# A change to a kernel

A Trainium2 kernel in raw Bass. Each change is traced through the code before it is run; then its result is given, and at the end why.

## The inputs

From the reference program:

~~~python
kernel_name = 'mk_conv_seq_d2_conv_nhwc768_r2_0c302d'
_drawn_inputs = setup_inputs
def setup_inputs(seed: int=0):
    np.random.seed(seed)
    _w = jnp.asarray
    def _rec_inputs():
        import jax
        import jax.numpy as jnp
        _gk = jax.random.key(seed)
        x = -2.692e-05 + 0.9999 * jax.random.normal(jax.random.fold_in(_gk, 1), (4, 45, 90, 384), jnp.float32)
        return x
    x = _rec_inputs()
    def _L0_conv_setup():
        import jax, jax.numpy as jnp
        import numpy as np
        NUM_BLOCKS = 8
        BLOCK = 48
        FACTOR = 1
        LAM = 0.01
        FRAC = 1.0
        SCALE = 0.02
        def _softshrink(v, lam):
            return jnp.where(v > lam, v - lam, jnp.where(v < -lam, v + lam, 0.0))
        key = jax.random.key(seed)
        k1, k2, k3, k4, k5 = jax.random.split(key, 5)
        B, H, W, C = (4, 45, 90, 384)
        x = jax.random.normal(k1, (B, H, W, C), jnp.float32)
        w1 = SCALE * jax.random.normal(k2, (2, NUM_BLOCKS, BLOCK, BLOCK * FACTOR), jnp.float32)
        b1 = SCALE * jax.random.normal(k3, (2, NUM_BLOCKS, BLOCK * FACTOR), jnp.float32)
        w2 = SCALE * jax.random.normal(k4, (2, NUM_BLOCKS, BLOCK * FACTOR, BLOCK), jnp.float32)
        b2 = SCALE * jax.random.normal(k5, (2, NUM_BLOCKS, BLOCK), jnp.float32)
        return {'x': x, 'w1': w1, 'b1': b1, 'w2': w2, 'b2': b2}
    _L0_conv_all = _L0_conv_setup()
    _L0_conv_in = {k: v for k, v in _L0_conv_all.items() if k in ('w1', 'b1', 'w2', 'b2')}
    del _L0_conv_all
    def _L1_conv_setup():
        import jax, jax.numpy as jnp
        import numpy as np
        NUM_BLOCKS = 8
        SPARSITY = 0.01
        HARD_FRAC = 1.0
        HSF = 1
        SCALE = 0.02
        def _softshrink(v, lam):
            return jnp.sign(v) * jnp.maximum(jnp.abs(v) - lam, 0.0)
        key = jax.random.key(seed)
        ks = jax.random.split(key, 5)
        B, H, W, C = (4, 45, 90, 384)
        nb, bs = (NUM_BLOCKS, C // NUM_BLOCKS)
        x = jax.random.normal(ks[0], (B, H, W, C), jnp.float32)
        w1 = SCALE * jax.random.normal(ks[1], (2, nb, bs, bs * HSF), jnp.float32)
        b1 = SCALE * jax.random.normal(ks[2], (2, nb, bs * HSF), jnp.float32)
        w2 = SCALE * jax.random.normal(ks[3], (2, nb, bs * HSF, bs), jnp.float32)
        b2 = SCALE * jax.random.normal(ks[4], (2, nb, bs), jnp.float32)
        return {'x': x, 'w1': w1, 'b1': b1, 'w2': w2, 'b2': b2}
    _L1_conv_all = _L1_conv_setup()
    _L1_conv_in = {k: v for k, v in _L1_conv_all.items() if k in ('w1', 'b1', 'w2', 'b2')}
    del _L1_conv_all
    return {'x': x, 'L0_conv_w1': _L0_conv_in['w1'], 'L0_conv_b1': _L0_conv_in['b1'], 'L0_conv_w2': _L0_conv_in['w2'], 'L0_conv_b2': _L0_conv_in['b2'], 'L1_conv_w1': _L1_conv_in['w1'], 'L1_conv_b1': _L1_conv_in['b1'], 'L1_conv_w2': _L1_conv_in['w2'], 'L1_conv_b2': _L1_conv_in['b2']}
def setup_inputs(seed=0):
    import zlib
    import numpy as np
    out = dict(_drawn_inputs(seed))
    spreads = {}
    factors = {'L0_conv_w1': 8.0,
     'L0_conv_b1': 8.0,
     'L0_conv_w2': 8.0,
     'L0_conv_b2': 8.0,
     'L1_conv_w1': 4.64,
     'L1_conv_b1': 8.0,
     'L1_conv_w2': 3.845,
     'L1_conv_b2': 3.753}
    for name, (base, spread) in spreads.items():
        noise = np.random.default_rng([zlib.crc32(name.encode()), seed]).standard_normal(out[name].shape)
        drawn = base * np.exp(spread * noise) if base else spread * noise
        out[name] = jnp.asarray(drawn.astype(out[name].dtype))
    for name, factor in factors.items():
        out[name] = (out[name] * factor).astype(out[name].dtype)
    return out
~~~

## The kernel

This version passes the check below.

~~~python
from contextlib import ExitStack
import numpy as np
import concourse.bass as bass
from concourse import mybir
F32 = mybir.dt.float32
ALU = mybir.AluOpType
ACT = mybir.ActivationFunctionType
B, H, W, C = 4, 45, 90, 384
KW, KWP = 23, 24
BS, NBLK = 48, 8
LAM = 0.01
HALVES = 2
HC = C // HALVES
TASKS = B * HALVES
STEP = 4
STEPS = -(-KW // STEP)
NSTEPS = TASKS * STEPS
GROUPS = -(-H // 4)
XCH = 8
NXC = -(-H // XCH)
IMGS, FS, BT, JR = 3, 4, 3, 3
LAST_POOL = (1, 4, 7, 10)
JSETS = [(0, 3), (3, 6), (6, 9), (9, 11), (11, 12)]
KH = [0] + [k for j in range(1, H // 2 + 1) for k in (j, H - j)]
def constants():
    norm = 1 / np.sqrt(H * W)
    w, kw, h, kh = np.arange(W), np.arange(KWP), np.arange(H), np.array(KH)
    parts = {}
    def put(name, rows, *at):
        full = np.zeros((128, rows.shape[1]))
        for a in at or (0,):
            full[a:a + rows.shape[0]] = rows
        parts[name] = full
    aw = 2 * np.pi * (np.outer(w, kw) % W) / W
    live = kw < KW
    put("w_fwd", np.concatenate([np.cos(aw) * live, -np.sin(aw) * live, np.zeros((W, 64 - 2 * KWP))], 1))
    ah = 2 * np.pi * (np.outer(h, kh) % H) / H
    co, si = np.cos(ah) * norm, np.sin(ah) * norm
    put("h_fwd", np.stack([np.concatenate([co, -si], 1), np.concatenate([si, co], 1)], 1).reshape(2 * H, 2 * H))
    put("h_inv_re", -np.concatenate([co.T, si.T], 1), 0, 64)
    put("h_inv_im", -np.concatenate([-si.T, co.T], 1), 0, 64)
    weight = np.where(kw == 0, 1.0, 2.0)[:KW, None]
    ai = aw.T[:KW]
    rows = np.stack([np.cos(ai) * weight, -np.sin(ai) * weight], 1).reshape(2 * KW, W)
    put("w_inv", np.concatenate([rows, np.zeros((2 * KW, 128 - W))], 1), 0, 64)
    put("ident", np.eye(128))
    sign = np.ones((128, 1))
    sign[BS:2 * BS] = -1
    put("sign", sign)
    lam = np.zeros((128, 1))
    lam[[BS, 64 + BS]] = LAM
    put("lam", lam)
    at, where = 0, {}
    for name, a in parts.items():
        where[name] = (at, a.shape[1])
        at += a.shape[1]
    return np.concatenate(list(parts.values()), 1).astype(np.float32), where
WCOLS = {"w10": HALVES * 2 * 64, "w20": HALVES * 2 * 64, "w1": 2 * HALVES * 2 * (2 * BS + 1), "w21": NBLK * 2 * BS,
         "bias0": HALVES * 2, "bias1": NBLK}
def weights(l0_w1, l0_b1, l0_w2, l0_b2, l1_w1, l1_b1, l1_w2, l1_b2):
    w = {n: np.zeros((128, m), np.float32) for n, m in WCOLS.items()}
    w10, w20 = w["w10"].reshape(128, HALVES, 2, 64), w["w20"].reshape(128, HALVES, 2, 64)
    w1, w21 = w["w1"].reshape(128, 2, HALVES * 2, 2 * BS + 1), w["w21"].reshape(128, NBLK, 2 * BS)
    bias0 = w["bias0"].reshape(128, HALVES, 2)
    bias0[:], w["bias1"][:] = 1.0, 1.0
    for n in range(NBLK):
        f, q, ab = n // 4, n // 2 % 2, n % 2
        w10[64 * ab:64 * ab + BS, f, q, 0:BS] = l0_w1[0, n]
        w20[64 * q:64 * q + BS, f, ab, 0:BS] = l0_w2[0, n]
        w20[64 * q + BS, f, ab, 0:BS] = l0_b2[0, n]
        bias0[64 * q:64 * q + BS, f, ab] = l0_b1[0, n]
        for i in range(2):
            w21[2 * BS, n, i * BS:(i + 1) * BS] = l1_b2[i, n]
            w["bias1"][i * BS:(i + 1) * BS, n] = l1_b1[i, n]
            for o in range(2):
                w1[64 * ab:64 * ab + BS, i, n // 2, o * BS:(o + 1) * BS] = l1_w1[i ^ o, n]
                w21[i * BS:(i + 1) * BS, n, o * BS:(o + 1) * BS] = l1_w2[i ^ o, n]
    return np.concatenate(list(w.values()), 1)
def kws(g):
    return min(STEP, KW - STEP * (g % STEPS))
def schedule():
    order = [("fwd", 0, g) for g in range(GROUPS)]
    order += [("load", 0), ("load", 1), ("a", 0), ("x", 0)]
    fwd, inv = [[] for _ in range(NSTEPS + 2)], [[] for _ in range(NSTEPS + 2)]
    for s in range(NSTEPS):
        t, i = divmod(s, STEPS)
        if 1 <= i < 4 and t + 1 < TASKS:
            fwd[s] = [("fwd", t + 1, 4 * (i - 1) + k) for k in range(4)]
        if i >= 3 and 0 < t < TASKS - 1:
            inv[s] = [("inv", t - 1, 3 * (i - 3) + k) for k in range(3)]
        if i == 0 and t > 1:
            inv[s] = [("inv", t - 2, 9 + k) for k in range(3)]
    held = [("inv", TASKS - 2, g) for g in range(GROUPS)]
    for s, n in ((NSTEPS - 2, 2), (NSTEPS - 1, 2), (NSTEPS, 3)):
        inv[s], held = held[:n], held[n:]
    for s in range(NSTEPS + 2):
        t, i = divmod(s, STEPS)
        if s + 2 < NSTEPS:
            order.append(("load", s + 2))
        if 0 < s <= NSTEPS:
            order.append(("c1", s - 1))
        order += inv[s][0:1]
        if s > 1:
            order.append(("e", s - 2))
        order += inv[s][1:2]
        if s < NSTEPS:
            order.append(("c0", s))
        if 0 < s <= NSTEPS:
            order.append(("d1", s - 1))
        if s < NSTEPS:
            order.append(("d0", s))
        if s < 3:
            order.append(("x", 2 * s + 1))
        order += fwd[s][0:2]
        if s + 1 < NSTEPS:
            order.append(("a", s + 1))
        if i == 2 and 0 < t < TASKS:
            order += [("rows", t - 1, j) for j in range(JR)]
        order += fwd[s][2:4]
        if s < 2:
            order.append(("x", 2 * s + 2))
        if 0 < s <= NSTEPS:
            order.append(("t", s - 1))
        order += inv[s][2:3]
    order += held
    order += [("rows", TASKS - 1, j) for j in range(JR)]
    order += [("inv", TASKS - 1, g) for g in range(GROUPS)]
    return order
def spectral_layers(nc, x, wts, const, out, where):
    ctx = ExitStack()
    with ctx:
        sb = lambda name, shape: ctx.enter_context(nc.sbuf_tensor(name, shape, F32))
        sem = lambda name: ctx.enter_context(nc.semaphore(name))
        scr_f = [nc.dram_tensor(f"scr_f{t}", (H, 2, KWP, HC), F32, kind="Internal").ap() for t in range(TASKS)]
        scr_i = [nc.dram_tensor(f"scr_i{t}", (KWP, 2, H, HC), F32, kind="Internal").ap() for t in range(TASKS)]
        img = [sb(f"img{k}", [128, H, HC]) for k in range(IMGS)]
        cst = sb("cst", [128, const.shape[1]])
        K = {n: cst[:, a:a + m] for n, (a, m) in where.items()}
        wt = sb("wt", [128, sum(WCOLS.values())])
        at, V = 0, {}
        for n, m in WCOLS.items():
            V[n] = wt[:, at:at + m]
            at += m
        w10 = [V["w10"].rearrange("p (f q o) -> p f q o", f=HALVES, q=2), sb("w10_neg", [128, HALVES, 2, 64])]
        w20 = V["w20"].rearrange("p (f q o) -> p f q o", f=HALVES, q=2)
        w1 = V["w1"].rearrange("p (r n o) -> p r n o", r=2, n=HALVES * 2)
        w21 = V["w21"].rearrange("p (n o) -> p n o", n=NBLK)
        bias0, bias1 = V["bias0"].rearrange("p (f q) -> p f q", f=HALVES), V["bias1"]
        fs = [sb(f"fs{k}", [128, 2 * HC]) for k in range(FS)]
        bt = [sb(f"bt{k}", [128, STEP * HC + 16]) for k in range(BT)]
        xs = [sb(f"xs{k}", [128, 2, STEP, 2 * H]) for k in range(2)]
        o10 = sb("o10", [128, 2, STEP * H])
        p0 = sb("p0", [128, 2, STEP * H])
        ev = sb("ev", [128, 2, H])
        nt = [sb(f"nt{k}", [128, 2, STEP, 64]) for k in range(2)]
        o11 = sb("o11", [128, 4, STEP, 64])
        p1 = sb("p1", [128, 2, 2 * HC])
        ns = sb("ns", [128, 2, 4, 2, BS])
        et = [sb(f"et{k}", [128, STEP, HC]) for k in range(2)]
        jr = [sb(f"jr{k}", [128, 3, 2 * HC]) for k in range(JR)]
        ps = ctx.enter_context(nc.psum_tensor("ps", [128, 8, 512], F32))
        P0, P1, P2, P3 = 0, 2, 4, 6
        c_ld = sem("const_loaded")
        w_ld = sem("weights_loaded")
        y_last = sem("y_of_last_task_stored")
        i_act, i_pool = sem("last_inv_copied_act"), sem("last_inv_added_pool")
        w_ok = sem("weights_ready")
        pads = sem("pads_cleared")
        x_clr = [sem(f"x{k}_spare_rows_cleared") for k in range(IMGS)]
        x_odd = sem("x0_odd_chunks_spare_rows_cleared")
        j_clr = sem("inverse_rows_spare_cleared")
        x_ld = [[sem(f"x{k}_{c}_loaded") for c in range(NXC)] for k in range(IMGS)]
        x_first = [[sem(f"x{k}_{c}_first_loaded") for c in range(NXC)] for k in range(2)]
        y_st = [[sem(f"y{k}_{c}_stored") for c in range(NXC)] for k in range(IMGS)]
        f_mm, f_cp = sem("fwd_product"), sem("fwd_copied")
        f_st = [sem(f"f{k}_stored") for k in range(FS)]
        b_ld = [sem(f"b{k}_loaded") for k in range(BT)]
        a_mm, a_act, a_dve = sem("a_product"), sem("a_copied_act"), sem("a_copied_dve")
        c0_mm, c0_act, c0_dve = sem("c0_product"), sem("c0_relu_act"), sem("c0_relu_dve")
        d0_mm, d0_p, d0_ss, d0_ev, d0_sym, re_ok = (sem("d0_product"), sem("d0_clipped"), sem("d0_shrunk"), sem("d0_kw0_shrunk"),
                                                  sem("d0_kw0_even"), sem("re_added"))
        c1_mm, c1_act, c1_dve = sem("c1_product"), sem("c1_relu_act"), sem("c1_relu_dve")
        d1_mm, d1_p, d1_ss = sem("d1_product"), sem("d1_clipped"), sem("d1_shrunk")
        t_mm, t_add = sem("t_product"), sem("t_added")
        e_mm, e_act, e_dve = sem("e_product"), sem("e_copied_act"), sem("e_copied_dve")
        e_st = [sem(f"e{k}_stored") for k in range(2)]
        j_ld = [sem(f"j{k}_loaded") for k in range(JR)]
        i_mm, i_add = sem("inv_product"), sem("inv_added")
        order = schedule()
        NT = NSTEPS
        jset = {g: j for j, (a, b) in enumerate(JSETS) for g in range(a, b)}
        def bank_of(t, j):
            n = t * len(JSETS) + j
            return n % JR, n // JR
        def set_dmas(j):
            return 1 if JSETS[j][0] == GROUPS - 1 else 2
        def rows_landed(t, j):
            k, _ = bank_of(t, j)
            n = t * len(JSETS) + j
            return sum(16 * set_dmas(m % len(JSETS)) for m in range(k, n + 1, JR))
        def f_dmas(g):
            return 1 if g == GROUPS - 1 else 2
        def f_stored(t, g):
            n = t * GROUPS + g
            return sum(16 * f_dmas(m % GROUPS) for m in range(n % FS, n + 1, FS))
        def hrows(g):
            return 4 * g, min(4 * g + 4, H)
        def x_loaded(t, c):
            k, used = t % IMGS, t // IMGS
            if k < 2:
                return (x_ld[k][c], 16 * used) if used else (x_first[k][c], 16)
            return x_ld[k][c], 16 * (used + 1)
        def last_added(g):
            if g in LAST_POOL:
                return i_pool, LAST_POOL.index(g) + 1
            return i_add, (TASKS - 1) * GROUPS + len([m for m in range(g + 1) if m not in LAST_POOL])
        def block_no(t, n):
            return 4 * (t % HALVES) + n
        block = ctx.enter_context(nc.Block())
        @block.sync
        def _(sp):
            sp.dma_start(cst[:, :], const).then_inc(c_ld, 16)
            for kind, *what in order:
                if kind == "fwd":
                    t, g = what
                    n, (h0, h1) = t * GROUPS + g, hrows(g)
                    k = n % FS
                    sp.wait_ge(f_cp, n + 1)
                    for r in range(f_dmas(g)):
                        a, b = h0 + 2 * r, min(h0 + 2 * r + 2, h1)
                        sp.dma_start(scr_f[t][a:b].rearrange("h e k c -> (e k) h c"),
                                     fs[k][64 * r:64 * r + 2 * KWP, 0:(b - a) * HC].rearrange("q (h c) -> q h c", c=HC)).then_inc(f_st[k], 16)
                if kind == "load":
                    s, = what
                    t, i = divmod(s, STEPS)
                    if i == 0:
                        for g in range(GROUPS - FS, GROUPS):
                            sp.wait_ge(f_st[(t * GROUPS + g) % FS], f_stored(t, g))
                    if s < BT:
                        sp.wait_ge(pads, 1 + s)
                    if s >= BT:
                        sp.wait_ge(a_mm, 2 * (s - BT + 1))
                    rows = scr_f[t].rearrange("h e k c -> (h e) k c")[:, STEP * i:STEP * i + kws(s), :]
                    sp.dma_start(bt[s % BT][0:2 * H, 0:kws(s) * HC].rearrange("p (k c) -> p k c", c=HC), rows).then_inc(b_ld[s % BT], 16)
                if kind == "e":
                    s, = what
                    t, i = divmod(s, STEPS)
                    sp.wait_ge(e_act, s + 1)
                    sp.wait_ge(e_dve, s + 1)
                    sp.dma_start(scr_i[t][STEP * i:STEP * i + STEP].rearrange("k e h c -> (e h) k c"),
                                 et[s % 2][0:2 * H, :, :]).then_inc(e_st[s % 2], 16)
                if kind == "rows" or (kind == "inv" and what[1] in (2, 5)):
                    t, j = what if kind == "rows" else (what[0], jset[what[1]] + JR)
                    k, used = bank_of(t, j)
                    if j == 0:
                        for e in range(2):
                            sp.wait_ge(e_st[(t * STEPS + STEPS - 1 - e) % 2], 16 * ((t * STEPS + STEPS - 1 - e) // 2 + 1))
                    if not used:
                        sp.wait_ge(j_clr, j + 1)
                    if used:
                        m = t * len(JSETS) + j - JR
                        sp.wait_ge(i_mm, m // len(JSETS) * GROUPS + JSETS[m % len(JSETS)][1])
                    g0, g1 = JSETS[j]
                    rows = scr_i[t].rearrange("k e h c -> (k e) h c")
                    if g0 == GROUPS - 1:
                        sp.dma_start(jr[k][0:2 * KWP, 0, 0:HC], rows[:, 4 * g0, :]).then_inc(j_ld[k], 16)
                    else:
                        four = rows[:, 4 * g0:4 * g1, :].rearrange("q (g r s) c -> q g r (s c)", r=2, s=2)
                        for r in range(2):
                            sp.dma_start(jr[k][64 * r:64 * r + 2 * KWP, 0:g1 - g0, :], four[:, :, r, :]).then_inc(j_ld[k], 16)
                if kind == "inv" and what[0] == TASKS - 1:
                    g, (h0, h1), (b, f) = what[1], hrows(what[1]), divmod(TASKS - 1, HALVES)
                    sp.wait_ge(*last_added(g))
                    sp.dma_start(out[b, h0:h1, :, f * HC:(f + 1) * HC].rearrange("h w c -> w h c"), img[(TASKS - 1) % IMGS][0:W, h0:h1, :]).then_inc(y_last, 16)
            sp.wait_ge(y_last, 16 * GROUPS)
        @block.gpsimd
        def _(pool):
            for c in range(1, NXC, 2):
                nc.gpsimd.memset(img[0][64:128, c * XCH:min(c * XCH + XCH, H), :], 0.0).then_inc(x_odd, 1)
            pool.wait_ge(x_odd, NXC // 2)
            for t in bt:
                nc.gpsimd.memset(t[:], 0.0).then_inc(pads, 1)
            for t in (o11, *nt, ns):
                nc.gpsimd.memset(t[:], 0.0).then_inc(pads, 1)
            pool.wait_ge(pads, 7)
            for k in (1, 2):
                nc.gpsimd.memset(img[k][64:128, :, :], 0.0).then_inc(x_clr[k], 1)
                pool.wait_ge(x_clr[k], 1)
            def refill(t, c):
                k, t1 = t % IMGS, t + IMGS
                if t1 < TASKS:
                    r0, r1 = c * XCH, min(c * XCH + XCH, H)
                    b, f = divmod(t1, HALVES)
                    pool.wait_ge(y_st[k][c], 16 * (t // IMGS + 1))
                    pool.dma_start(img[k][0:W, r0:r1, :], x[b, r0:r1, :, f * HC:(f + 1) * HC].rearrange("h w c -> w h c")).then_inc(x_ld[k][c], 16)
            for kind, *what in order:
                if kind == "d0":
                    s, = what
                    pool.wait_ge(a_act, s + 1)
                    pool.wait_ge(a_dve, s + 1)
                    pool.wait_ge(d0_ss, 2 * s + 2)
                    pool.wait_ge(d0_sym, 2 * (s // STEPS + 1))
                    re = xs[s % 2][:, :, 0:kws(s), 0:H]
                    nc.gpsimd.tensor_tensor(re, re, nt[s % 2][:, :, 0:kws(s), 0:H], ALU.subtract).then_inc(re_ok, 1)
                    if s < NXC:
                        r0, r1 = s * XCH, min(s * XCH + XCH, H)
                        pool.dma_start(img[2][0:W, r0:r1, :], x[1, r0:r1, :, 0:HC].rearrange("h w c -> w h c")).then_inc(x_ld[2][s], 16)
                if kind == "inv" and what[0] < TASKS - 1 and (what[1] % 2 == 1 or what[1] == GROUPS - 1):
                    t, g = what
                    c, k, (b, f) = g // 2, t % IMGS, divmod(t, HALVES)
                    r0, r1 = c * XCH, min(c * XCH + XCH, H)
                    pool.wait_ge(i_add, t * GROUPS + g + 1)
                    pool.dma_start(out[b, r0:r1, :, f * HC:(f + 1) * HC].rearrange("h w c -> w h c"), img[k][0:W, r0:r1, :]).then_inc(y_st[k][c], 16)
                    if c > 0:
                        refill(t, c - 1)
                if kind == "inv" and what[0] == TASKS - 1 and what[1] in LAST_POOL:
                    t, g = what
                    n, (h0, h1) = LAST_POOL.index(g), hrows(g)
                    pool.wait_ge(i_act, n + 1)
                    y = img[t % IMGS][0:W, h0:h1, :].rearrange("p (r s) c -> p r (s c)", r=2)
                    nc.gpsimd.tensor_tensor(y, p1[0:W], y, ALU.add).then_inc(i_pool, 1)
                if kind == "load" and what[0] % STEPS == 3 and what[0] // STEPS >= 2:
                    refill(what[0] // STEPS - 2, NXC - 1)
            for t in range(TASKS - IMGS, TASKS - 1):
                for c in range(NXC):
                    pool.wait_ge(y_st[t % IMGS][c], 16 * (t // IMGS + 1))
        @block.scalar
        def _(act):
            for c in range(NXC):
                r0, r1 = c * XCH, min(c * XCH + XCH, H)
                act.wait_ge(x_odd if c % 2 else x_clr[0], c // 2 + 1)
                act.dma_start(img[0][0:W, r0:r1, :], x[0, r0:r1, :, 0:HC].rearrange("h w c -> w h c")).then_inc(x_first[0][c], 16)
            act.dma_start(wt[:, :], wts).then_inc(w_ld, 16)
            for kind, *what in order:
                if kind == "fwd" and what[0] > 0:
                    t, g = what
                    n, (h0, h1) = t * GROUPS + g, hrows(g)
                    k, rows, cols = n % FS, (112, 2 * KWP)[g == GROUPS - 1], min(2, h1 - h0) * HC
                    if n >= FS:
                        act.wait_ge(f_st[k], f_stored((n - FS) // GROUPS, (n - FS) % GROUPS))
                    act.wait_ge(f_mm, n + 1)
                    nc.scalar.activation(fs[k][0:rows, 0:cols], ps[0:rows, P3 + g % 2, 0:cols], ACT.Copy).then_inc(f_cp, 1)
                if kind == "x":
                    c, = what
                    r0, r1 = c * XCH, min(c * XCH + XCH, H)
                    act.wait_ge(x_clr[1], 1)
                    act.dma_start(img[1][0:W, r0:r1, :], x[0, r0:r1, :, HC:2 * HC].rearrange("h w c -> w h c")).then_inc(x_first[1][c], 16)
                if kind == "a":
                    s, = what
                    act.wait_ge(a_mm, 2 * s + 1)
                    nc.scalar.activation(xs[s % 2][:, 0, 0:kws(s), :], ps[:, P0, 0:kws(s) * 2 * H].rearrange("p (k m) -> p k m", m=2 * H), ACT.Copy).then_inc(a_act, 1)
                if kind == "c0":
                    s, = what
                    if s == 0:
                        act.wait_ge(w_ld, 16)
                    act.wait_ge(c0_mm, s + 1)
                    nc.scalar.activation(o10[:, 0, 0:kws(s) * H], ps[:, P1, 0:kws(s) * H], ACT.Relu,
                                         bias=bias0[:, s // STEPS % HALVES, 0:1]).then_inc(c0_act, 1)
                if kind == "d0":
                    s, = what
                    act.wait_ge(d0_mm, s + 1)
                    nc.scalar.activation(p0[:, :, 0:kws(s) * H], ps[:, P1:P1 + 2, 0:kws(s) * H], ACT.Relu).then_inc(d0_p, 1)
                if kind == "c1":
                    s, = what
                    n = kws(s) * H
                    for q in range(2):
                        b = block_no(s // STEPS, 2 * q)
                        act.wait_ge(c1_mm, 2 * s + 2)
                        nc.scalar.activation(o11[0:2 * BS + 1, 2 * q, 0:kws(s), 0:H],
                                             ps[0:2 * BS + 1, P2, q * STEP * H:q * STEP * H + n].rearrange("p (k m) -> p k m", m=H), ACT.Relu, bias=bias1[0:2 * BS + 1, b:b + 1]).then_inc(c1_act, 1)
                if kind == "d1":
                    s, = what
                    for p in range(2):
                        rows = 64 + H if 2 * p + 2 <= kws(s) else H
                        act.wait_ge(d1_mm, 2 * s + p + 1)
                        nc.scalar.activation(p1[0:rows, p, :], ps[0:rows, P2 + p, 0:2 * HC], ACT.Relu).then_inc(d1_p, 1)
                if kind == "e":
                    s, = what
                    if s >= 2:
                        act.wait_ge(e_st[s % 2], 16 * (s // 2))
                    act.wait_ge(e_mm, s + 1)
                    nc.scalar.activation(et[s % 2][0:2 * H, 0::2, :], ps[0:2 * H, P0, 0:2 * HC].rearrange("p (k c) -> p k c", c=HC), ACT.Copy).then_inc(e_act, 1)
                if kind == "inv" and what[0] == TASKS - 1 and what[1] in LAST_POOL:
                    t, g = what
                    n, B0 = LAST_POOL.index(g), 2 * (g % 4)
                    act.wait_ge(i_mm, t * GROUPS + g + 1)
                    act.wait_ge(d1_ss, 2 * NT)
                    if n > 0:
                        act.wait_ge(i_pool, n)
                    nc.scalar.activation(p1[0:W], ps[0:W, B0:B0 + 2, 0:2 * HC], ACT.Copy).then_inc(i_act, 1)
        @block.vector
        def _(dve):
            for c in range(0, NXC, 2):
                nc.vector.memset(img[0][64:128, c * XCH:min(c * XCH + XCH, H), :], 0.0).then_inc(x_clr[0], 1)
            for t in jr:
                nc.vector.memset(t[:], 0.0).then_inc(j_clr, 1)
            for kind, *what in order:
                if kind == "fwd" and what[0] == 0:
                    t, g = what
                    h0, h1 = hrows(g)
                    k, rows, cols = g % FS, (112, 2 * KWP)[g == GROUPS - 1], min(2, h1 - h0) * HC
                    if g >= FS:
                        dve.wait_ge(f_st[k], f_stored(0, g - FS))
                    dve.wait_ge(f_mm, g + 1)
                    nc.vector.tensor_copy(fs[k][0:rows, 0:cols], ps[0:rows, P3 + g % 2, 0:cols]).then_inc(f_cp, 1)
                if kind == "load" and what[0] == 0:
                    dve.wait_ge(c_ld, 16)
                    dve.wait_ge(w_ld, 16)
                    nc.vector.tensor_scalar(w10[1][:], w10[0], -1.0, None, ALU.mult).then_inc(w_ok, 1)
                    v = w20[:, :, :, 0:BS].rearrange("p f n o -> p (f n) o")
                    nc.vector.tensor_scalar(v, v, K["lam"], 0.5, ALU.add, ALU.mult).then_inc(w_ok, 1)
                    v = w1[0:112, 1, :, 0:BS]
                    nc.vector.tensor_scalar(v, v, -1.0, None, ALU.mult).then_inc(w_ok, 1)
                    v = w21[0:2 * BS, :, 0:BS]
                    nc.vector.tensor_scalar(v, v, K["sign"][0:2 * BS, :], None, ALU.mult).then_inc(w_ok, 1)
                    v = w21[2 * BS:2 * BS + 1, :, :]
                    nc.vector.tensor_scalar(v, v, LAM, None, ALU.add).then_inc(w_ok, 1)
                    dve.wait_ge(w_ok, 5)
                if kind == "a":
                    s, = what
                    dve.wait_ge(a_mm, 2 * s + 2)
                    nc.vector.tensor_copy(xs[s % 2][:, 1, 0:kws(s), :], ps[:, P0 + 1, 0:kws(s) * 2 * H].rearrange("p (k m) -> p k m", m=2 * H)).then_inc(a_dve, 1)
                if kind == "c0":
                    s, = what
                    dve.wait_ge(c0_mm, s + 1)
                    nc.vector.tensor_scalar(o10[:, 1, 0:kws(s) * H], ps[:, P1 + 1, 0:kws(s) * H],
                                            bias0[:, s // STEPS % HALVES, 1:2], 0.0, ALU.add, ALU.max).then_inc(c0_dve, 1)
                if kind == "d0":
                    s, = what
                    n, t0, even = kws(s), nt[s % 2], s % STEPS == 0
                    dve.wait_ge(d0_p, s + 1)
                    for q in range(2):
                        if even:
                            nc.vector.scalar_tensor_tensor(out=ev[:, q, :], in0=p0[:, q, 0:H], scalar=LAM, in1=ps[:, P1 + q, 0:H],
                                                           op0=ALU.min, op1=ALU.subtract).then_inc(d0_ev, 1)
                        k0 = int(even)
                        nc.vector.scalar_tensor_tensor(out=t0[:, q, k0:n, 0:H], in0=p0[:, q, k0 * H:n * H].rearrange("p (k m) -> p k m", m=H), scalar=LAM,
                                                       in1=ps[:, P1 + q, k0 * H:n * H].rearrange("p (k m) -> p k m", m=H),
                                                       op0=ALU.min, op1=ALU.subtract).then_inc(d0_ss, 1)
                    if even:
                        dve.wait_ge(d0_ev, 2 * (s // STEPS + 1))
                        one, two = (ev[:, :, k:H:2].unsqueeze(3).to_broadcast([128, 2, H // 2, 2]) for k in (1, 2))
                        nc.vector.tensor_tensor(t0[:, :, 0, 1:H].rearrange("p q (j r) -> p q j r", r=2), one, two, ALU.add).then_inc(d0_sym, 1)
                        nc.vector.tensor_tensor(t0[:, :, 0, 0:1], ev[:, :, 0:1], ev[:, :, 0:1], ALU.add).then_inc(d0_sym, 1)
                if kind == "c1":
                    s, = what
                    n = kws(s) * H
                    for q in range(2):
                        b = block_no(s // STEPS, 2 * q + 1)
                        dve.wait_ge(c1_mm, 2 * s + 2)
                        nc.vector.tensor_scalar(o11[0:2 * BS + 1, 2 * q + 1, 0:kws(s), 0:H],
                                                ps[0:2 * BS + 1, P2 + 1, q * STEP * H:q * STEP * H + n].rearrange("p (k m) -> p k m", m=H),
                                                bias1[0:2 * BS + 1, b:b + 1], 0.0, ALU.add, ALU.max).then_inc(c1_dve, 1)
                if kind == "d1":
                    s, = what
                    for p in range(2):
                        rows = 64 + H if 2 * p + 2 <= kws(s) else H
                        dve.wait_ge(d1_p, 2 * s + p + 1)
                        nc.vector.scalar_tensor_tensor(out=ns[0:rows, p].rearrange("p n r c -> p (n r c)"), in0=p1[0:rows, p, :], scalar=2 * LAM,
                                                       in1=ps[0:rows, P2 + p, 0:2 * HC], op0=ALU.min, op1=ALU.subtract).then_inc(d1_ss, 1)
                if kind == "t":
                    s, = what
                    dve.wait_ge(t_mm, s + 1)
                    for p in range(2):
                        rows = 64 + H if 2 * p + 2 <= kws(s) else H
                        v = ns[0:rows, p, :, 0, :]
                        nc.vector.tensor_tensor(v, ps[0:rows, P1, 256 * p:256 * p + 256].rearrange("p (n c) -> p n c", c=64)[:, :, 0:BS], v, ALU.add).then_inc(t_add, 1)
                if kind == "e":
                    s, = what
                    n = kws(s) // 2
                    if s >= 2:
                        dve.wait_ge(e_st[s % 2], 16 * (s // 2))
                    dve.wait_ge(e_mm, s + 1)
                    nc.vector.tensor_copy(et[s % 2][0:2 * H, 1:2 * n:2, :], ps[0:2 * H, P0 + 1, 0:n * HC].rearrange("p (k c) -> p k c", c=HC)).then_inc(e_dve, 1)
                if kind == "inv" and (what[0] < TASKS - 1 or what[1] not in LAST_POOL):
                    t, g = what
                    h0, h1 = hrows(g)
                    B0 = P3 if t < TASKS - 1 else 2 * (g % 4)
                    dve.wait_ge(i_mm, t * GROUPS + g + 1)
                    y = img[t % IMGS][0:W, h0:h1, :]
                    if h1 - h0 == 4:
                        y, p = y.rearrange("p (r s) c -> p r (s c)", r=2), ps[0:W, B0:B0 + 2, 0:2 * HC]
                    else:
                        y, p = y.rearrange("p h c -> p (h c)"), ps[0:W, B0, 0:HC]
                    nc.vector.tensor_tensor(y, p, y, ALU.add).then_inc(i_add, 1)
        @block.tensor
        def _(pe):
            mm = nc.tensor.matmul
            pe.wait_ge(c_ld, 16)
            tenant = [[], []]
            def vacate(bank):
                for sem_, n in tenant[bank]:
                    pe.wait_ge(sem_, n)
            for kind, *what in order:
                if kind == "fwd":
                    t, g = what
                    h0, h1 = hrows(g)
                    if g % 2 == 0:
                        pe.wait_ge(*x_loaded(t, g // 2))
                    vacate(g % 2)
                    for r in range(f_dmas(g)):
                        a, b = h0 + 2 * r, min(h0 + 2 * r + 2, h1)
                        last = mm(ps[64 * r:64 * r + 64, P3 + g % 2, 0:(b - a) * HC], K["w_fwd"],
                                  img[t % IMGS][:, a:b, :].rearrange("p h c -> p (h c)"), start=True, stop=True)
                    last.then_inc(f_mm, 1)
                    tenant[g % 2] = [(f_cp, t * GROUPS + g + 1)]
                if kind == "inv":
                    t, g = what
                    j = jset[g]
                    k, _ = bank_of(t, j)
                    if g == JSETS[j][0]:
                        pe.wait_ge(j_ld[k], rows_landed(t, j))
                    at = g - JSETS[j][0]
                    if t < TASKS - 1:
                        B0 = P3
                        vacate(0)
                        vacate(1)
                    else:
                        B0 = 2 * (g % 4)
                        if g < 4:
                            pe.wait_ge(i_add, t * GROUPS)
                            pe.wait_ge(t_add, 2 * NT)
                            pe.wait_ge(d0_ss, 2 * NT)
                            pe.wait_ge(e_act, NT)
                            pe.wait_ge(e_dve, NT)
                        elif g - 4 in LAST_POOL:
                            pe.wait_ge(i_act, LAST_POOL.index(g - 4) + 1)
                        else:
                            pe.wait_ge(*last_added(g - 4))
                    h0, h1 = hrows(g)
                    for r in range((h1 - h0 + 1) // 2):
                        n = min(2, h1 - h0 - 2 * r) * HC
                        last = mm(ps[:, B0 + r, 0:n], K["w_inv"][64 * r:64 * r + 64, :], jr[k][64 * r:64 * r + 64, at, 0:n], start=True, stop=True)
                    last.then_inc(i_mm, 1)
                    tenant[0] = tenant[1] = [(i_add, t * GROUPS + g + 1)]
                if kind == "a":
                    s, = what
                    if s >= 3:
                        pe.wait_ge(e_act, s - 2)
                        pe.wait_ge(e_dve, s - 2)
                    pe.wait_ge(b_ld[s % BT], 16 * (s // BT + 1))
                    for q in range(2):
                        for k in range(kws(s)):
                            for ab in range(2):
                                at = k * HC + (2 * q + ab) * BS
                                last = mm(ps[64 * ab:64 * ab + 64, P0 + q, k * 2 * H:(k + 1) * 2 * H], bt[s % BT][:, at:at + 64],
                                          K["h_fwd"], start=True, stop=True)
                        last.then_inc(a_mm, 1)
                if kind == "c0":
                    s, = what
                    n, f, xt = kws(s) * H, s // STEPS % HALVES, xs[s % 2]
                    if s == 0:
                        pe.wait_ge(w_ok, 5)
                    pe.wait_ge(a_act, s + 1)
                    pe.wait_ge(a_dve, s + 1)
                    if s > 0:
                        pe.wait_ge(d0_ss, 2 * s)
                    if s > 1:
                        pe.wait_ge(t_add, 2 * s - 2)
                    for im in range(2):
                        for ab in range(2):
                            for q in range(2):
                                k = slice(64 * ab, 64 * ab + 64)
                                last = mm(ps[64 * q:64 * q + 64, P1 + ab, 0:n], w10[im][k, f, q, :], xt[k, q, 0:kws(s), im * H:(im + 1) * H],
                                          start=im == 0, stop=im == 1)
                    last.then_inc(c0_mm, 1)
                if kind == "d0":
                    s, = what
                    n, f = kws(s) * H, s // STEPS % HALVES
                    pe.wait_ge(c0_act, s + 1)
                    pe.wait_ge(c0_dve, s + 1)
                    for q in range(2):
                        for ab in range(2):
                            k = slice(64 * q, 64 * q + 64)
                            last = mm(ps[64 * ab:64 * ab + 64, P1 + q, 0:n], w20[k, f, ab, :], o10[k, ab, 0:n], start=True, stop=True)
                    last.then_inc(d0_mm, 1)
                if kind == "c1":
                    s, = what
                    n, f, xt = kws(s) * H, s // STEPS % HALVES, xs[s % 2]
                    pe.wait_ge(re_ok, s + 1)
                    if s > 0:
                        pe.wait_ge(d1_ss, 2 * s)
                    for q in range(2):
                        for im in range(2):
                            for ab in range(2):
                                k = slice(64 * ab, 64 * ab + 64)
                                last = mm(ps[0:2 * BS + 1, P2 + ab, q * STEP * H:q * STEP * H + n], w1[k, im, 2 * f + q, :],
                                          xt[k, q, 0:kws(s), im * H:(im + 1) * H], start=im == 0, stop=im == 1)
                        last.then_inc(c1_mm, 1)
                if kind == "d1":
                    s, = what
                    if s == 0:
                        pe.wait_ge(pads, 7)
                    pe.wait_ge(c1_act, 2 * s + 2)
                    pe.wait_ge(c1_dve, 2 * s + 2)
                    for p in range(2):
                        kw = min(2, kws(s) - 2 * p)
                        rows = 64 + H if kw == 2 else H
                        for b in range(4):
                            last = mm(ps[0:rows, P2 + p, b * 2 * BS:(b + 1) * 2 * BS],
                                      o11[:, b, 2 * p:2 * p + kw, :].rearrange("p k m -> p (k m)")[:, 0:rows],
                                      w21[:, block_no(s // STEPS, b), :], start=True, stop=True)
                        last.then_inc(d1_mm, 1)
                if kind == "t":
                    s, = what
                    pe.wait_ge(d1_ss, 2 * s + 2)
                    if s + 1 < NT:
                        pe.wait_ge(d0_ss, 2 * s + 4)
                    for p in range(2):
                        kw = min(2, kws(s) - 2 * p)
                        rows = 64 + H if kw == 2 else H
                        for q in range(2):
                            last = nc.tensor.transpose(ps[0:rows, P1, 256 * p + 128 * q:256 * p + 128 * q + 128],
                                                       nt[s % 2][:, q, 2 * p:2 * p + kw, :].rearrange("p k m -> p (k m)")[:, 0:rows], K["ident"])
                    last.then_inc(t_mm, 1)
                if kind == "e":
                    s, = what
                    if s + 2 < NT:
                        pe.wait_ge(a_act, s + 3)
                        pe.wait_ge(a_dve, s + 3)
                    pe.wait_ge(t_add, 2 * s + 2)
                    for p in range(2):
                        for im in range(2):
                            for r in range(min(2, kws(s) - 2 * p)):
                                k = slice(64 * r, 64 * r + 64)
                                last = mm(ps[0:2 * H, P0 + r, p * HC:(p + 1) * HC], K[("h_inv_re", "h_inv_im")[im]][k, :],
                                          ns[k, p, :, im, :], start=im == 0, stop=im == 1)
                    last.then_inc(e_mm, 1)
            pe.wait_ge(*last_added(GROUPS - 1))
            pe.wait_ge(i_pool, len(LAST_POOL))
    return nc
def kernel(**inputs):
    import concourse.bacc as bacc
    from concourse.bass_utils import run_bass_kernel_spmd
    nc = bacc.Bacc("TRN2", target_bir_lowering=False, num_devices=1)
    const, where = constants()
    arrays, args = {}, []
    arrays["x"] = np.ascontiguousarray(inputs["x"])
    arrays["weights"] = weights(*(np.asarray(inputs[f"L{l}_conv_{n}"]) for l in range(2) for n in ("w1", "b1", "w2", "b2")))
    arrays["const"] = const
    for name, a in arrays.items():
        args.append(nc.dram_tensor(name, a.shape, mybir.dt.from_np(a.dtype), kind="ExternalInput").ap())
    out = nc.dram_tensor("y", (B, H, W, C), F32, kind="ExternalOutput").ap()
    spectral_layers(nc, *args, out, where)
    r = run_bass_kernel_spmd(nc, [arrays], core_ids=[0])
    return r.results[0]["y"]
~~~

## The check

Each version is built for the chip and then run in the instruction-level simulator with its race detector on. The run must end, and the outputs must be finite and agree with the reference within bounds. A version can fail by a data race, a semaphore race, a deadlock, NaN or inf, wrong values, a read of memory that it has not written, or a refusal by the build. The simulator fills memory that was never written with NaN and refuses most reads of bytes that still belong to an earlier tile.

## Change 1, to the kernel above

~~~diff
--- before.py
+++ after.py
@@ -97,12 +97,10 @@
         t, i = divmod(s, STEPS)
         if s + 2 < NSTEPS:
             order.append(("load", s + 2))
-        if 0 < s <= NSTEPS:
-            order.append(("c1", s - 1))
-        order += inv[s][0:1]
-        if s > 1:
-            order.append(("e", s - 2))
-        order += inv[s][1:2]
+        c1 = [("c1", s - 1)] if 0 < s <= NSTEPS else []
+        e = [("e", s - 2)] if s > 1 else []
+        first, second = (e, c1) if s > 0 and len(inv[s - 1]) == 3 else (c1, e)
+        order += first + inv[s][0:1] + second + inv[s][1:2]
         if s < NSTEPS:
             order.append(("c0", s))
         if 0 < s <= NSTEPS:
@@ -114,7 +112,7 @@
         order += fwd[s][0:2]
         if s + 1 < NSTEPS:
             order.append(("a", s + 1))
-        if i == 2 and 0 < t < TASKS:
+        if i == 1 and 0 < t < TASKS:
             order += [("rows", t - 1, j) for j in range(JR)]
         order += fwd[s][2:4]
         if s < 2:
@@ -123,7 +121,7 @@
             order.append(("t", s - 1))
         order += inv[s][2:3]
     order += held
-    order += [("rows", TASKS - 1, j) for j in range(JR)]
+    order += [("rows", TASKS - 1, j) for j in range(len(JSETS))]
     order += [("inv", TASKS - 1, g) for g in range(GROUPS)]
     return order
 def spectral_layers(nc, x, wts, const, out, where):
@@ -198,6 +196,10 @@
             k, _ = bank_of(t, j)
             n = t * len(JSETS) + j
             return sum(16 * set_dmas(m % len(JSETS)) for m in range(k, n + 1, JR))
+        def set_rows(t, j):
+            if t == TASKS - 1 and j >= JR:
+                return bt[j - JR][:, 0:(JSETS[j][1] - JSETS[j][0]) * 2 * HC].rearrange("p (g c) -> p g c", c=2 * HC)
+            return jr[bank_of(t, j)[0]]
         def f_dmas(g):
             return 1 if g == GROUPS - 1 else 2
         def f_stored(t, g):
@@ -249,7 +251,7 @@
                     sp.wait_ge(e_dve, s + 1)
                     sp.dma_start(scr_i[t][STEP * i:STEP * i + STEP].rearrange("k e h c -> (e h) k c"),
                                  et[s % 2][0:2 * H, :, :]).then_inc(e_st[s % 2], 16)
-                if kind == "rows" or (kind == "inv" and what[1] in (2, 5)):
+                if kind == "rows" or (kind == "inv" and what[0] < TASKS - 1 and what[1] in (2, 5)):
                     t, j = what if kind == "rows" else (what[0], jset[what[1]] + JR)
                     k, used = bank_of(t, j)
                     if j == 0:
@@ -257,17 +259,19 @@
                             sp.wait_ge(e_st[(t * STEPS + STEPS - 1 - e) % 2], 16 * ((t * STEPS + STEPS - 1 - e) // 2 + 1))
                     if not used:
                         sp.wait_ge(j_clr, j + 1)
-                    if used:
+                    if t == TASKS - 1 and j >= JR:
+                        sp.wait_ge(a_mm, 2 * NT)
+                    elif used:
                         m = t * len(JSETS) + j - JR
                         sp.wait_ge(i_mm, m // len(JSETS) * GROUPS + JSETS[m % len(JSETS)][1])
                     g0, g1 = JSETS[j]
                     rows = scr_i[t].rearrange("k e h c -> (k e) h c")
                     if g0 == GROUPS - 1:
-                        sp.dma_start(jr[k][0:2 * KWP, 0, 0:HC], rows[:, 4 * g0, :]).then_inc(j_ld[k], 16)
+                        sp.dma_start(set_rows(t, j)[0:2 * KWP, 0, 0:HC], rows[:, 4 * g0, :]).then_inc(j_ld[k], 16)
                     else:
                         four = rows[:, 4 * g0:4 * g1, :].rearrange("q (g r s) c -> q g r (s c)", r=2, s=2)
                         for r in range(2):
-                            sp.dma_start(jr[k][64 * r:64 * r + 2 * KWP, 0:g1 - g0, :], four[:, :, r, :]).then_inc(j_ld[k], 16)
+                            sp.dma_start(set_rows(t, j)[64 * r:64 * r + 2 * KWP, 0:g1 - g0, :], four[:, :, r, :]).then_inc(j_ld[k], 16)
                 if kind == "inv" and what[0] == TASKS - 1:
                     g, (h0, h1), (b, f) = what[1], hrows(what[1]), divmod(TASKS - 1, HALVES)
                     sp.wait_ge(*last_added(g))
@@ -530,7 +534,7 @@
                     h0, h1 = hrows(g)
                     for r in range((h1 - h0 + 1) // 2):
                         n = min(2, h1 - h0 - 2 * r) * HC
-                        last = mm(ps[:, B0 + r, 0:n], K["w_inv"][64 * r:64 * r + 64, :], jr[k][64 * r:64 * r + 64, at, 0:n], start=True, stop=True)
+                        last = mm(ps[:, B0 + r, 0:n], K["w_inv"][64 * r:64 * r + 64, :], set_rows(t, j)[64 * r:64 * r + 64, at, 0:n], start=True, stop=True)
                     last.then_inc(i_mm, 1)
                     tenant[0] = tenant[1] = [(i_add, t * GROUPS + g + 1)]
                 if kind == "a":
~~~

### Trace

1. Hunks in order.
 - `schedule()`: c1(s-1) and e(s-2) swap places when `inv[s-1]` holds three groups. Buffers reached: xs, o11, ns, et; banks 0, 1, 4, 5.
 - `rows` for task t-1 moves from i == 2 to i == 1: jr, scr_i, e_st.
 - The tail issues five `rows` sets for task 7 instead of three.
 - `set_rows` places sets 3 and 4 of task 7 in bt[0] and bt[1], and all other sets in jr.
 - The in-inv row loads are limited to `what[0] < TASKS - 1`.
 - For task 7, j >= 3, the SP wait becomes `sp.wait_ge(a_mm, 2 * NT)` instead of the i_mm wait.
 - DMA destinations and the matmul operand go through `set_rows`; `j_ld[k]` is still the semaphore.

2. Swap of c1 and e. STEPS = 6, NSTEPS = 48. `inv[s]` has three entries at i = 3, 4, 5 (t = 1..6) and at i = 0 (t = 2..7), plus s = 48. The swap therefore first acts at s = 10 and is absent in early trips such as s = 2.
 At s = 10, e(8) on PE needs `a_act >= 11`, that is a(10), placed in trip 9. It also needs `t_add >= 18`, from t(8) in trip 9. Both are earlier in every engine's order, so no wait points forward.
 At s = 49 only e(47) exists, because c1 stops at s = 48.

3. Does the swap break ns? d1(s-1) on DVE overwrites ns, which e(s-2) reads on PE. The DVE e branch runs `dve.wait_ge(e_mm, s + 1)`, and e still precedes d1 in the trip, so the overwrite follows that wait.
 xs: the copies of a(s+1) wait on a_mm from matmuls issued after c1(s-1) on PE. The Trainium skill states that matmuls complete in program order, which covers this.
 o11 is rewritten by c1 after a c1_mm that follows the earlier d1 matmuls. Banks 4 and 5 remain behind `pe.wait_ge(d1_ss, 2 * s)`, and banks 0 and 1 behind the e_act/e_dve waits of a.

4. Rows at i == 1. For t = 2, trip s = 13: e(11), the last step of task 1, is placed earlier in that same trip. The SP waits name e_st[1] for step 11 and e_st[0] for step 10, so both have been issued on SP already.
 Bank reuse: rows (1, 0) has n = 5 and waits for set 2 of task 0, i_mm >= 9. Rows (1, 1) wants 11 and (1, 2) wants 12. inv(0, 9..11) sit in trip 12. No cycle, and every jr overwrite is behind the last read of that bank.

5. Tail space. Set 3 of task 7 is groups (9, 11): 2 * 2 * 192 = 768 columns; bt has 4 * 192 + 16 = 784. Set 4 needs 384. Both fit, and the `rearrange` splits 768 into g = 2, c = 384.
 Is bt free? bt was last read by the a matmuls; each a step increments a_mm twice, so 96 covers all 48 steps. The load DMAs were themselves awaited by PE through b_ld before those matmuls.

6. Could stale bt rows yield NaN or wrong sums? The matmul reads rows 64r..64r+63, while the DMA writes 48 of them. Rows 48..63 hold forward data that is finite, since loads cover rows 0..89. Rows 112..127 hold the memset zeros.
 `w_inv` has 46 live rows at 0 and 64, with zeros elsewhere, so the stale products are zero. Set 4 reads only r = 0, 192 columns, all written. Contents and bounds are good.

7. Semaphores of the tail. The bank index is still n % 3 with n = 35 + j. Set 0: n = 35, bank 2. Set 1: 36, bank 0. Set 2: 37, bank 1. Set 3: 38, bank 2. Set 4: 39, bank 0.
 So set 0 and set 3 increment `j_ld[2]`; set 1 and set 4 increment `j_ld[0]`. Only the data buffers were separated.

8. Does anything order set 3's increments after PE's wait for set 0? Before the change, set 3 waited for i_mm past group 3 of task 7, hence after PE had passed `pe.wait_ge(j_ld[k], rows_landed(t, j))` for set 0. That wait is now in the `elif` and is skipped.
 Its replacement, `a_mm >= 96`, is met before the final e steps complete: a(47) is placed in trip 46. SP thus issues rows 0, 1, 2, 3, 4 without any wait on j_ld or on a task 7 inverse product.

9. Values on `j_ld[2]`. Earlier uses are n = 2, 5, ..., 32. Call their sum V. PE waits for V + 32 for set 0. Four DMAs, two of set 0 and two of set 3, can be in flight together, supplying 64 increments. A mixture such as 16 from set 0 and 16 from set 3 reaches V + 32.
 Both issue from SP, but issue order there is not completion order: the Trainium skill says that completion is not FIFO per issuing engine and that two in-flight DMAs sharing one semaphore can satisfy a wait before the first has landed. Set 1's wait on `j_ld[0]` has the same exposure to set 4's single DMA.

10. Could jr or e_st waits supply the missing order indirectly? Rows (7, 0) waits for e_st and for i_mm of inv(6, 8), and rows 1 and 2 for inv(6, 10) and inv(6, 11). All concern task 6 or the scratch stores; none follows the landing of set 0 of task 7. Nothing closes the suspicion.

11. Remaining places. PE and DVE still meet the same i_mm/i_add counts for task 7. The removed `inv` row loads at groups 2 and 5 of task 7 are replaced by tail j = 3, 4, so each set is loaded exactly once and `rows_landed` totals are unchanged. No deadlock appears.

12. Weighing. Order, space and contents hold. The fault is that waits on `j_ld[2]` and `j_ld[0]` for sets 0 and 1 of task 7 can be met by increments of sets 3 and 4. Reading jr before it lands would be a consequence of that ambiguous wait; the ambiguity itself exists on every schedule. The forecast is that the race detector reports a semaphore race.

Verdict before the run: it fails with a semaphore race (chance of passing: 9 in 100).

### Result

The version failed with a semaphore race.

~~~text
SemaphoreRace: SP (I-729) increments semaphore 196:j2_loaded from 352 to 368 and is not ordered after PE (I-7760)'s wait for it >= 352, which can be met by SP (I-720) (incremented it to 336), SP (I-721) (incremented it to 352) and also by SP (I-721) (incremented it to 352) and this update: on hardware the wait may pass after either.
~~~

## Trying a fix

Step 9 found it. With V = 320, I-720 and I-721 are set 0's loads, and I-729 is set 3's, able to help meet PE's `j_ld[2]` wait for 352. Sets 3 and 4 live in `bt[0]` and `bt[1]`; counting them on `b_ld[0]` and `b_ld[1]` separates both pairs.

~~~diff
--- before.py
+++ after.py
@@ -201,4 +201,8 @@
                 return bt[j - JR][:, 0:(JSETS[j][1] - JSETS[j][0]) * 2 * HC].rearrange("p (g c) -> p g c", c=2 * HC)
             return jr[bank_of(t, j)[0]]
+        def set_landed(t, j):
+            if t == TASKS - 1 and j >= JR:
+                return b_ld[j - JR], 16 * (len(range(j - JR, NT, BT)) + set_dmas(j))
+            return j_ld[bank_of(t, j)[0]], rows_landed(t, j)
         def f_dmas(g):
             return 1 if g == GROUPS - 1 else 2
@@ -268,9 +272,9 @@
                     rows = scr_i[t].rearrange("k e h c -> (k e) h c")
                     if g0 == GROUPS - 1:
-                        sp.dma_start(set_rows(t, j)[0:2 * KWP, 0, 0:HC], rows[:, 4 * g0, :]).then_inc(j_ld[k], 16)
+                        sp.dma_start(set_rows(t, j)[0:2 * KWP, 0, 0:HC], rows[:, 4 * g0, :]).then_inc(set_landed(t, j)[0], 16)
                     else:
                         four = rows[:, 4 * g0:4 * g1, :].rearrange("q (g r s) c -> q g r (s c)", r=2, s=2)
                         for r in range(2):
-                            sp.dma_start(set_rows(t, j)[64 * r:64 * r + 2 * KWP, 0:g1 - g0, :], four[:, :, r, :]).then_inc(j_ld[k], 16)
+                            sp.dma_start(set_rows(t, j)[64 * r:64 * r + 2 * KWP, 0:g1 - g0, :], four[:, :, r, :]).then_inc(set_landed(t, j)[0], 16)
                 if kind == "inv" and what[0] == TASKS - 1:
                     g, (h0, h1), (b, f) = what[1], hrows(what[1]), divmod(TASKS - 1, HALVES)
@@ -514,5 +518,5 @@
                     k, _ = bank_of(t, j)
                     if g == JSETS[j][0]:
-                        pe.wait_ge(j_ld[k], rows_landed(t, j))
+                        pe.wait_ge(*set_landed(t, j))
                     at = g - JSETS[j][0]
                     if t < TASKS - 1:
~~~

Each of `b_ld[0]` and `b_ld[1]` ends its 16 forward loads at 256, so PE now waits for 288 and 272. SP's `a_mm` wait for 96 puts the tail increments after every earlier PE wait on these semaphores, so no new ambiguity arises. `j_ld` receives nothing after sets 0 to 2. The new counts are the main risk, besides a memory race that the first report hid; the orders in steps 2 to 6 hold, so passing is likely. Chance of passing: 90 in 100.

The patched version passed the check.

The patched version passed, so the forecast holds in the simulator; it was not run on a chip. The patch cures the fault: sets 3 and 4 of task 7 no longer touch `j_ld`, and `b_ld[0]` and `b_ld[1]` take their increments only after SP's `a_mm` wait. It adds no wait and gives up no part of change 1. The run tested the hunks together, so it proves none of them alone, and the code shows no other place to mend.

## Why change 1 failed

The rule, from the message and the Trainium skill's page on DMA: no increment that can meet a wait for earlier data may be unordered both with that wait and with the increments it counts, since DMAs from one issuing engine do not complete in FIFO order.

The kernel before the change also shares `j_ld`; there set 3 waits for `i_mm` >= 87, which follows PE's wait for set 0, and set 4 waits for `i_mm` >= 90, which follows PE's wait for set 1.

A chip can be harmed: by that skill page, two in-flight DMAs on one semaphore can pass a wait before the earlier data has landed, so PE may read old `jr` rows. Not run on a chip.

The trace in hindsight. The forecast before the run of change 1 was right, by the real cause. Steps 7 to 9 decided it: shared bank index, lost `i_mm` wait, mixed increments.

Step 8 has one false detail: "waited for i_mm past group 3 of task 7". The old count is 84 + 3 = 87, met by group 2. The conclusion stands, since PE waits for set 0 at group 0.

The patched version passes with the c1/e swap, the earlier `rows`, the bt reuse and the stale rows 48..63 intact, which supports steps 2 to 6 in the simulator. The second exposure of step 9, set 4 against set 1, is absent there because set 4 counts on `b_ld[1]`.

To carry over. When a change moves a DMA's destination to a spare buffer and drops the old reuse wait, check whether that wait also kept apart the increments of the semaphore the DMA still shares with earlier loads.
